# A change to a kernel

A Trainium2 kernel in raw Bass. Each change is traced through the code before it is run; then its result is given, and at the end why.

## The inputs

From the reference program:

~~~python
kernel_name = 'mk_xattn_ffn_d1_seqx_r2_a49de9'
~~~

The reference program's inputs, by name, type and shape:

~~~text
x: float32 [2, 2048, 512]
ctx_768: float32 [2, 77, 384]
L0_xattn_Wq: float32 [512, 512]
L0_xattn_Wk: float32 [384, 512]
L0_xattn_Wv: float32 [384, 512]
L0_xattn_Wo: float32 [512, 512]
L0_xattn_bo: float32 [512]
L0_ffn_gate_w: float32 [8, 512]
L0_ffn_w1: float32 [8, 512, 2048]
L0_ffn_w2: float32 [8, 2048, 512]
~~~

## The kernel

This version passes the check below. Parts that the changes do not touch are left out, as marked.

~~~python
import concourse.bass as bass
from concourse import mybir
from concourse.alu_op_type import AluOpType as ALU
from contextlib import ExitStack
F32 = mybir.dt.float32
F32R = mybir.dt.float32r
BF16 = mybir.dt.bfloat16
U32 = mybir.dt.uint32
ACT = mybir.ActivationFunctionType
AX = mybir.AxisListType
P = 128
B, S, D = 2, 2048, 512
H, HD = 8, 64
J, CK = 77, 384
E, F = 8, 2048
CAP = 2 * S // E
KD, KC, KF = D // P, CK // P, F // P
HJ = H * J
HALF = HJ // 2
MAIN, REST = 6 * J, 2 * J
PAIR = 2 * J
CH = [(c * P, min(P, HJ - c * P)) for c in range(-(-HJ // P))]
NCH = len(CH)
WC = NCH * P
TPB = 2
NT = S // P
NBLK = B * NT // TPB
COLS = B * E
CT = CAP // P
EPS = 1e-5
CAND = 3
ROUNDS = 15
NV = 5
def xattn_expert_choice(nc, x, ctx, wq, wk, wv, wo, bo, gate_w, w1, w2, out):
    xn2_rows = nc.dram_tensor("xn2_rows", (B * S, D), F32, kind="Internal").ap()
# ... lines 36 to 39 left out
    top = ExitStack()
    with top:
        def sb(scope, name, shape, dt=F32):
            return scope.enter_context(nc.sbuf_tensor(name, shape, dt))
        def sem(name):
            return top.enter_context(nc.semaphore(name))
        ident = sb(top, "ident", [P, P])
# ... lines 47 to 60 left out
        XB = sb(top, "XB", [P, 2, TPB, D])
        XN = sb(top, "XN", [P, TPB, D])
        xTh = sb(top, "xTh", [P, TPB, D], F32R)
        xTl = sb(top, "xTl", [P, TPB, D], F32R)
        st1 = sb(top, "st1", [P, TPB, 6])
        mv1 = sb(top, "mv1", [P, TPB, 2])
        rs1 = sb(top, "rs1", [P, TPB])
        ve1 = sb(top, "ve1", [P, TPB])
        nb1 = sb(top, "nb1", [P, TPB])
        rows_in = XB[:].rearrange("p b t d -> p (b t) d")
        assert 2 * TPB == CT
        ps = top.enter_context(nc.psum_tensor("ps", [P, 8, 512], F32))
        thr = sb(top, "thr", [P, E])
        cand = sb(top, "cand", [P, E, CAND])
        bits = sb(top, "bits", [P, E, CAND])
        kept = sb(top, "kept", [P, E, CAND])
# ... lines 77 to 99 left out
        G, GF = 4, KF // 4
# ... lines 101 to 105 left out
        AH = sb(attn, "AH", [P, B, KD, HJ], F32R)
        AL = sb(attn, "AL", [P, B, KD, HJ], F32R)
        BH = sb(attn, "BH", [P, B, NCH, D], F32R)
        BL = sb(attn, "BL", [P, B, NCH, D], F32R)
# ... lines 110 to 112 left out
        wq_sb = w1_raw[:, 1]
        wk_sb, wv_sb = w2_raw[:, 0, 0:KC], w2_raw[:, 1, 0:KC]
        wo_sb = w1_raw[:, 0]
        ctxT = sb(init, "ctxT", [P, KC, B, J])
        wqT = sb(init, "wqT", [P, KD, D])
        kx = sb(init, "kx", [P, B, KD, PAIR])
        vx = sb(init, "vx", [P, B, KD, WC])
# ... lines 120 to 122 left out
        c_const = sem("c_const")
        CONSTS = 9
        c_vx = sem("c_vx")
        d_ctx, d_gw, d_wk, d_wv, d_wq, d_wo, d_bo = (sem(f"d_{n}") for n in "ctx gw wk wv wq wo bo".split())
        p_ctxT = sem("p_ctxT")
        e_ctxT = sem("e_ctxT")
        p_kv = sem("p_kv")
        e_kv = sem("e_kv")
        p_wqT = sem("p_wqT")
        e_wqT = sem("e_wqT")
        p_fold = sem("p_fold")
        e_hi = sem("e_hi")
        e_lo = sem("e_lo")
        folds = [("A", b, dk) for b in range(B) for dk in range(KD)] + [("B", b, c) for b in range(B) for c in range(NCH)]
        def fold_bufs(n):
            kind, b, c = folds[n]
            pair = ps[:, 2 * (n % 4):2 * (n % 4) + 2, :]
            if kind == "A":
                src = pair[:, :, 0:HALF]
                hi, lo = (t[:, b, c, :].rearrange("p (h j) -> p h j", h=2) for t in (AH, AL))
            else:
                src = pair[:, 0, :]
                hi, lo = BH[:, b, c, :], BL[:, b, c, :]
            return src, hi, lo
        d_x = [sem(f"d_x{i}") for i in range(2)]
        d_xr = [sem(f"d_xr{i}") for i in range(2)]
        d_x1 = [sem(f"d_x1{i}") for i in range(2)]
        d_xn2 = [sem(f"d_xn2{i}") for i in range(2)]
# ... lines 151 to 153 left out
             "v_st1 v_mv1 g_ve1 g_rs1 g_nb1 a_xn p_xT a_xTh v_xTl p_s v_max v_nmax a_exp v_rec g_prob "
             "p_pT a_tails v_tails a_pTh v_pTl p_o g_xr v_x1 v_st2 v_mv2 g_ve2 g_rs2 g_nb2 a_xn2 p_xn2T a_xn2T p_g "
             "v_gmax v_gsub a_gexp v_gsum v_grec v_gate").split())
        def sp_setup(sp):
            sp.dma_start(ctx_sb[:], ctx.rearrange("b j c -> j b c")).then_inc(d_ctx, 16)
            sp.dma_start(gw_sb[:], gate_w).then_inc(d_gw, 16)
            sp.dma_start(XB[:, 0], x_blk[0]).then_inc(d_x[0], 16)
            sp.dma_start(wk_sb, wk.rearrange("(c p) n -> p c n", p=P)).then_inc(d_wk, 16)
            sp.dma_start(wv_sb, wv.rearrange("(c p) n -> p c n", p=P)).then_inc(d_wv, 16)
            sp.dma_start(wq_sb, wq.rearrange("(c p) n -> p c n", p=P)).then_inc(d_wq, 16)
            sp.dma_start(wo_sb, wo.rearrange("(c p) n -> p c n", p=P)).then_inc(d_wo, 16)
            for t in range(TPB):
                sp.dma_start(bo_rows[:, t, :], bo.partition_broadcast(P)).then_inc(d_bo, 16)
            sp.dma_start(XB[:, 1], x_blk[1]).then_inc(d_x[1], 16)
        def pool_setup(pool):
            pool.memset(ident[:], 0.0).then_inc(c_zero, 1)
            pool.wait_ge(c_zero, 1)
            pool.affine_select(out=ident[:], in_=ident[:], compare_op=ALU.not_equal, fill=1.0, base=0,
# ... lines 172 to 174 left out
            pool.affine_select(out=before_bf[:], in_=before_f[:], compare_op=ALU.is_gt, fill=0.0, base=0,
                               pattern=[[1, P]], channel_multiplier=-1).then_inc(c_const, 1)
            pool.memset(ones_bf[:], 1.0).then_inc(c_const, 1)
            pool.memset(eps_c[:], EPS).then_inc(c_const, 1)
            pool.memset(pow_c[:], -0.5).then_inc(c_const, 1)
            pool.memset(minus_c[:], -1.0).then_inc(c_const, 1)
            pool.iota(col_iota[:], pattern=[[1, P]], base=0, channel_multiplier=0,
                      allow_small_or_imprecise_dtypes=True).then_inc(c_const, 1)
            pool.iota(quarter_iota[:], pattern=[[1, CT]], base=0, channel_multiplier=0,
                      allow_small_or_imprecise_dtypes=True).then_inc(c_const, 1)
            pool.iota(part_iota[:], pattern=[[0, 1]], base=0, channel_multiplier=1,
                      allow_small_or_imprecise_dtypes=True).then_inc(c_const, 1)
            pool.iota(tile_iota[:], pattern=[[NT, B], [0, E], [1, NT]], base=0, channel_multiplier=0,
                      allow_small_or_imprecise_dtypes=True).then_inc(c_const, 1)
            pool.wait_ge(c_const, CONSTS)
            pool_rstd(pool, mv1, ve1, rs1, nb1, v_mv1, g_ve1, g_rs1, g_nb1, a_xn, 0)
            pool.memset(vx[:], 0.0).then_inc(c_vx, 1)
        def pe_setup(pe):
            pe.wait_ge(c_ident, 1)
# ... lines 194 to 210 left out
                                                ctxT[:, c, :, :].rearrange("p b j -> p (b j)"),
                                                start=(c == 0), stop=(c == KC - 1))
                last.then_inc(p_kv, 1)
                if w is wk_sb:
                    pe.wait_ge(a_xn, 1)
                    pe_xT()
            pe.wait_ge(d_wq, 16)
            pe.wait_ge(v_xTl, 1)
            for t in range(KD):
                bank = (0, 1, 6, 7)[t]
                for dk in range(KD):
                    last = nc.tensor.transpose(ps[:, bank, dk * P:(dk + 1) * P],
                                               wq_sb[:, dk, t * P:(t + 1) * P], ident[:])
            last.then_inc(p_wqT, 1)
            pe.wait_ge(c_const, CONSTS)
            pe.wait_ge(e_wqT, 1)
            pe.wait_ge(e_kv, 2)
            pe.wait_ge(d_wo, 16)
            for n, (kind, b, c) in enumerate(folds):
                if n >= 4:
                    pe.wait_ge(e_lo, n - 3)
                if kind == "A":
                    for t in range(KD):
                        last = nc.tensor.matmul(ps[:, 2 * (n % 4) + t // 2, (t % 2) * PAIR:(t % 2 + 1) * PAIR],
                                                wqT[:, t, c * P:(c + 1) * P], kx[:, b, t, :],
                                                start=True, stop=True)
                else:
                    lo, hi = c * P, (c + 1) * P
                    ts = [t for t in range(KD) if t * PAIR < hi and (t + 1) * PAIR > lo]
                    for t in ts:
                        last = nc.tensor.matmul(ps[:, 2 * (n % 4), :], vx[:, b, t, lo:hi], wo_sb[:, t, :],
                                                start=(t == ts[0]), stop=(t == ts[-1]))
                last.then_inc(p_fold, 1)
        def act_setup(act):
            act_normalise(act, XB[:, 0], rs1, nb1, XN, g_nb1, a_xn, 0)
            act_xTh(act, 0)
            for n in range(len(folds)):
                act.wait_ge(p_fold, n + 1)
                src, hi, _ = fold_bufs(n)
                nc.scalar.activation(hi, src, ACT.Copy).then_inc(e_hi, 1)
        def dve_setup(dve):
            nc.vector.memset(kx[:], 0.0)
            dve.wait_ge(p_ctxT, 1)
            nc.vector.tensor_copy(gwT[:].rearrange("p c e -> p (c e)"), ps[:, 1, 0:KD * E])
            nc.vector.tensor_copy(ctxT[:].rearrange("p c b j -> p (c b j)"),
                                  ps[:, 0, 0:KC * B * J]).then_inc(e_ctxT, 1)
            dve.wait_ge(d_x[0], 16)
            stats(XB[:, 0], st1, v_st1)
            dve.wait_ge(v_st1, 1)
            aggregate(st1, mv1, v_mv1)
            dve.wait_ge(e_ctxT, 1)
            dve.wait_ge(c_const, CONSTS)
            for m, (dst, step, bank) in enumerate(((kx, 0, 2), (vx, PAIR, 4))):
                dve.wait_ge(p_kv, m + 1)
                if m == 1:
                    dve.wait_ge(c_vx, 1)
                for t in range(KD):
                    for h in range(2):
                        at = step * t + h * J
                        last = nc.vector.tensor_copy(
                            dst[h * HD:(h + 1) * HD, :, t, at:at + J],
                            ps[h * HD:(h + 1) * HD, bank + t // 2,
                               (t % 2) * B * J:(t % 2 + 1) * B * J].rearrange("p (b j) -> p b j", b=B))
                last.then_inc(e_kv, 1)
                if m == 0:
                    dve_xTl(dve, 0)
            dve.wait_ge(p_wqT, 1)
            for t in range(KD):
                last = nc.vector.tensor_copy(wqT[:, t, :], ps[:, (0, 1, 6, 7)[t], :])
            last.then_inc(e_wqT, 1)
            for n in range(len(folds)):
                dve.wait_ge(e_hi, n + 1)
                src, hi, lo = fold_bufs(n)
                nc.vector.tensor_tensor(lo, src, hi.bitcast(F32), ALU.subtract).then_inc(e_lo, 1)
        init.close()
        tiles = ExitStack()
        XR = sb(tiles, "XR", [P, 2, TPB, D])
        PR = sb(tiles, "PR", [P, TPB, H, J])
        pTh = sb(tiles, "pTh", [P, TPB, NCH, P], F32R)
        pTl = sb(tiles, "pTl", [P, TPB, NCH, P], F32R)
        X1 = sb(tiles, "X1", [P, 2, TPB, D])
        XN2 = sb(tiles, "XN2", [P, 2, TPB, D])
        xn2T = sb(tiles, "xn2T", [P, TPB, D])
        st2 = sb(tiles, "st2", [P, TPB, 6])
        mv2 = sb(tiles, "mv2", [P, TPB, 2])
        rs2 = sb(tiles, "rs2", [P, TPB])
        ve2 = sb(tiles, "ve2", [P, TPB])
        nb2 = sb(tiles, "nb2", [P, TPB])
        nmax = sb(tiles, "nmax", [P, TPB, H])
        smax = sb(tiles, "smax", [P, TPB, H])
        ssum = sb(tiles, "ssum", [P, TPB * H])
        srec = sb(tiles, "srec", [P, TPB * H])
        gmax = sb(tiles, "gmax", [P, TPB])
        gexp = sb(tiles, "gexp", [P, TPB, E])
        gsub = sb(tiles, "gsub", [P, TPB, E])
        gsum = sb(tiles, "gsum", [P, TPB])
        grec = sb(tiles, "grec", [P, TPB])
        FIRST, LAST = -1, NBLK
        LOOP = (4, NBLK // B + 2)
        def steps(eng, body):
            for i in range(FIRST, LOOP[0]):
                body(i, i % 2, i // 2, lambda n: 0 <= n < NBLK)
            with eng.Fori(LOOP[0] // 2, LOOP[1] // 2, 1) as k:
                for u in range(2):
                    body(2 * k + u, u, k, lambda n: True)
            for i in range(LOOP[1], LAST + 1):
                body(i, i % 2, i // 2, lambda n: 0 <= n < NBLK)
        def transposed(i, has):
            return has(i + 1) and not at(i, -1)
        def tile_scores(t):
            return ps[:, 2 * t:2 * t + 2, 0:HALF].rearrange("p s (h j) -> p s h j", j=J)
        TAIL = CH[-1][1]
# ... lines 323 to 329 left out
        SLOTS = 3
        GATED = NBLK // B + 2
        CHOICE = GATED + ROUNDS // SLOTS
        def at(i, n):
            return isinstance(i, int) and i == n
        def round_at(i, slot):
            if not isinstance(i, int):
                return None
            k = (i - GATED) * SLOTS + slot - (SLOTS - 1)
            return k if 0 <= k < ROUNDS else None
        def choice(bank):
            inside, sums = ps[:, bank, 128:128 + E * NT], ps[:, bank, 256:256 + E * NT]
            return inside, sums, ps[:, bank, 384:384 + E * CAND], ps[:, bank, 416:416 + NV * CT]
        BANK = (0, 7)
        def round_bank(b, k):
            return BANK[1] if b == 1 else 0 if k % SLOTS == 0 else 3
        chained = [0]
        def link(ins):
            chained[0] += 1
            ins.then_inc(s_link, 1)
            nc.vector.wait_ge(s_link, chained[0])
        def u32(t):
            return t[:].bitcast(U32)
        def spread(t):
            return t[:].unsqueeze(2).broadcast_to([P, E, NT])
        def each_cand(t):
            return t.unsqueeze(2).broadcast_to([P, E, CAND])
        def dve_narrow(dve, b, k):
            n = b * ROUNDS + k + 1
            counts = choice(round_bank(b, k))[2].rearrange("p (e m) -> p e m", m=CAND)
            dve.wait_ge(s_tot, n)
            nc.vector.scalar_tensor_tensor(out=kept[:], in0=counts, scalar=float(CAP), in1=cand[:],
                                           op0=ALU.is_ge, op1=ALU.mult).then_inc(s_kept, 1)
            dve.wait_ge(s_kept, n)
            nc.vector.tensor_reduce(best[:], kept[:], AX.X, ALU.max).then_inc(s_best, 1)
            dve.wait_ge(s_best, n)
            nc.vector.tensor_tensor(thr[:], thr[:], best[:], ALU.max).then_inc(s_thr, 1)
        def dve_round(dve, b, k):
            n = b * ROUNDS + k + 1
            if k == 0:
                dve.wait_ge(v_gate, (b + 1) * (NBLK // B))
                if b == 0:
                    nc.vector.memset(chain[:], 1.0)
                    link(nc.vector.memset(hit[:, 0, 0, 0:1], 0.0))
                    nc.vector.memset(chain[:, :, 0:1], 0.0)
                for m in range(CAND):
                    nc.vector.memset(bits[:, :, m:m + 1], 2.0 ** (32 * m - 95))
                nc.vector.memset(thr[:], 0.0).then_inc(s_init, 1)
                dve.wait_ge(s_init, b + 1)
            else:
                dve_narrow(dve, b, k - 1)
                dve.wait_ge(s_thr, n - 1)
                dve.wait_ge(s_bits, n - 1)
            nc.vector.tensor_tensor(u32(cand), each_cand(u32(thr)), u32(bits), ALU.bitwise_or).then_inc(s_cand, 1)
            dve.wait_ge(s_cand, n)
            shape = [P, E, CAND, NT]
            nc.vector.tensor_tensor(hit[:], probs[:, b].unsqueeze(2).broadcast_to(shape),
                                    cand[:].unsqueeze(3).broadcast_to(shape), ALU.is_ge).then_inc(s_hit, 1)
            nc.vector.tensor_scalar(u32(bits), u32(bits), 2, None, ALU.logical_shift_right).then_inc(s_bits, 1)
            dve.wait_ge(s_hit, n)
            with nc.allow_low_precision(reason="counts up to 16 are exact in bfloat16"):
                nc.vector.tensor_reduce(cnt[:], hit[:].rearrange("p e m t -> p (e m) t"), AX.X,
                                        ALU.add).then_inc(s_cnt, 1)
        def pe_round(pe, b, k):
            pe.wait_ge(s_cnt, b * ROUNDS + k + 1)
            nc.tensor.matmul(choice(round_bank(b, k))[2], ones_bf[:], cnt[:], start=True, stop=True).then_inc(s_tot, 1)
        def dve_masks(dve, b):
            dve_narrow(dve, b, ROUNDS - 1)
            dve.wait_ge(s_thr, (b + 1) * ROUNDS)
            nc.vector.tensor_tensor(tied[:], probs[:, b], spread(thr), ALU.is_equal)
            link(nc.vector.tensor_tensor(above[:], probs[:, b], spread(thr), ALU.is_gt))
            with nc.allow_low_precision(reason="counts up to 16 are exact in bfloat16"):
                nc.vector.tensor_reduce(cnt[:, 0:E], above[:], AX.X, ALU.add).then_inc(s_mask, 1)
        def pe_before(pe, b, m):
            pe.wait_ge(s_mask, 2 * b + m + 1)
            inside, sums, counts, _ = choice(BANK[b])
            if m == 0:
                nc.tensor.matmul(counts[:, 0:E], ones_bf[:], cnt[:, 0:E], start=True, stop=True)
            flat = (tied, chosen)[m][:].rearrange("p c t -> p (c t)")
            nc.tensor.matmul(inside, before_bf[:], flat, start=True, stop=True)
            nc.tensor.matmul(sums, ones_bf[:], flat, start=True, stop=True).then_inc(s_before, 1)
        def dve_places(dve, b, m):
            dve.wait_ge(s_before, 2 * b + m + 1)
            inside, sums, _, _ = choice(BANK[b])
            link(nc.vector.tensor_tensor_scan(run[:].rearrange("p c t -> p (c t)"),
                                              chain[:].rearrange("p c t -> p (c t)"), sums, 0.0, ALU.mult, ALU.add))
            link(nc.vector.tensor_tensor(run2[:], run[:], sums.rearrange("p (c t) -> p c t", t=NT), ALU.subtract))
            nc.vector.tensor_tensor(place[:], run2[:], inside.rearrange("p (c t) -> p c t", t=NT),
                                    ALU.add).then_inc(s_placed, 1)
            dve.wait_ge(s_placed, 2 * b + m + 1)
        def dve_chosen(dve, b):
            dve.wait_ge(s_before, 2 * b + 1)
            nc.vector.tensor_scalar(room[:], choice(BANK[b])[2][:, 0:E], -1.0, float(CAP), ALU.mult, ALU.add)
            dve_places(dve, b, 0)
            link(nc.vector.tensor_tensor(q1[:], place[:], spread(room), ALU.is_lt))
            link(nc.vector.tensor_tensor(q2[:], q1[:], tied[:], ALU.mult))
            nc.vector.tensor_tensor(chosen[:], q2[:], above[:], ALU.add).then_inc(s_mask, 1)
        def dve_gate_parts(b):
            prob = probs[:, b]
            link(nc.vector.tensor_copy(gp[0][:], prob))
            link(nc.vector.tensor_tensor(rest1[:], prob, gp[0][:], ALU.subtract))
            link(nc.vector.tensor_copy(gp[1][:], rest1[:]))
            link(nc.vector.tensor_tensor(rest2[:], rest1[:], gp[1][:], ALU.subtract))
            link(nc.vector.tensor_copy(gp[2][:], rest2[:]))
        def dve_rows(dve, b):
            link(nc.vector.tensor_scalar(q1[:], place[:], float(P), None, ALU.is_ge))
            link(nc.vector.scalar_tensor_tensor(out=q2[:], in0=place[:], scalar=float(2 * P), in1=q1[:],
                                                op0=ALU.is_ge, op1=ALU.add))
            link(nc.vector.scalar_tensor_tensor(out=quarter[:], in0=place[:], scalar=float(3 * P), in1=q2[:],
                                                op0=ALU.is_ge, op1=ALU.add))
            link(nc.vector.scalar_tensor_tensor(out=q1[:], in0=quarter[:], scalar=float(-P), in1=place[:],
                                                op0=ALU.mult, op1=ALU.add))
            link(nc.vector.scalar_tensor_tensor(out=q2[:], in0=q1[:], scalar=1.0, in1=chosen[:],
                                                op0=ALU.add, op1=ALU.mult))
            link(nc.vector.tensor_scalar(row[:, b], q2[:], -1.0, None, ALU.add))
# ... lines 445 to 447 left out
            def each(t):
                return t.unsqueeze(2).broadcast_to(shape)
# ... lines 450 to 462 left out
        def dve_one_hot(c):
            shape = [P, NT, P]
            nc.vector.tensor_tensor(hot[:], rows_flat[:, bass.ds(c * NT, NT)].unsqueeze(2).broadcast_to(shape),
                                    col_iota[:].unsqueeze(1).broadcast_to(shape), ALU.is_equal).then_inc(h_hot, 1)
        def pe_lookup(pe, c, bank):
            pe.wait_ge(h_hot, c + 1)
            for t in range(NT):
                last = nc.tensor.matmul(choice(bank)[3], hot[:, t, :],
                                        vals_flat[:, bass.ds(c * (NT * NV * CT) + t * NV * CT, NV * CT)],
                                        start=(t == 0), stop=(t == NT - 1))
            last.then_inc(h_used, 1)
        def dve_found(dve, c, bank):
            dve.wait_ge(h_used, c + 1)
            nc.vector.tensor_copy(found[:].rearrange("p v q -> p (v q)"), choice(bank)[3]).then_inc(h_found, 1)
            dve.wait_ge(h_found, c + 1)
            nc.vector.tensor_tensor(fsum[:], found[:, 2, :], found[:, 3, :], ALU.add).then_inc(h_fsum, 1)
            nc.vector.scalar_tensor_tensor(out=flat_idx[:, bass.ds(c * CT, CT)], in0=found[:, 1, :], scalar=float(P),
                                           in1=found[:, 0, :], op0=ALU.mult, op1=ALU.add)
            dve.wait_ge(h_fsum, c + 1)
            nc.vector.tensor_tensor(flat_gate[:, bass.ds(c * CT, CT)], fsum[:], found[:, 4, :],
                                    ALU.add).then_inc(h_idx, 1)
# ... lines 484 to 494 left out
        def passed(eng, sem, value):
            eng.wait_ge(sem, value)
            eng.sem_inc(f_passed, 1)
        def sp_weights(sp, i, e, g, wait):
            a, b = w1_g[e, :, :, g * GF * P:(g + 1) * GF * P], w2_g[e, :, g * GF:(g + 1) * GF, :]
            if wait:
                passed(sp, f_w2l, i * KF + (g - 1) * GF)
            sp.dma_start(w1_raw[:, g % 2], a).then_inc(f_raw[g % 2], 16)
            sp.dma_start(w2_raw[:, g % 2], b).then_inc(f_raw[g % 2], 16)
        def sp_attention(sp):
# ... lines 505 to 531 left out
            def has_(has, n):
                return has(n) if isinstance(n, int) else True
            def early(i, n, k):
                return n >= k if isinstance(n, int) else True
            for i in range(-2, 4):
                if i == -1:
                    sp.wait_ge(p_fold, len(folds))
                step(i, i % 2, i // 2, lambda n: 0 <= n < NBLK)
            with sp.Fori(2, NBLK // 2 - 2, 1) as k:
# ... lines 541 to 548 left out
        def pool_rstd(pool, mv, ve, rs, nb, ready, mid, scaled, done, used, n):
            pool.wait_ge(ready, n + 1)
            if not isinstance(n, int) or n > 0:
                pool.wait_ge(used, n)
            pool.tensor_tensor(nb[:], mv[:, :, 0], minus_c[:], ALU.mult)
            pool.tensor_tensor(ve[:], mv[:, :, 1], eps_c[:], ALU.add).then_inc(mid, 1)
            pool.wait_ge(mid, n + 1)
            pool.tensor_tensor(rs[:], ve[:], pow_c[:], ALU.pow).then_inc(scaled, 1)
            pool.wait_ge(scaled, n + 1)
            pool.tensor_tensor(nb[:], nb[:], rs[:], ALU.mult).then_inc(done, 1)
# ... lines 559 to 575 left out
        def pool_attention(pool):
            def step(i, u, half, has):
                if has(i - 1):
                    if at(i, 1):
                        pool.wait_ge(d_bo, 16 * TPB)
                    pool.wait_ge(d_xr[1 - u], 16 * half + 16 * u)
                    pool.tensor_tensor(XR[:, 1 - u], XR[:, 1 - u], bo_rows[:], ALU.add).then_inc(g_xr, 1)
                if at(i, NBLK):
                    pool_gather(pool, 0, True)
# ... lines 585 to 588 left out
                if has(i):
                    for t in range(TPB):
                        pool.wait_ge(v_rec, 2 * i + t + 1)
                        over = srec[:, t * H:(t + 1) * H].unsqueeze(2).broadcast_to([P, H, J])
                        pool.tensor_tensor(PR[:, t], PR[:, t], over, ALU.mult).then_inc(g_prob, 1)
            steps(pool, step)
        def act_gate_exp(act, n):
            act.wait_ge(v_gsub, n + 1)
            nc.scalar.activation(gexp[:], gsub[:], ACT.Exp).then_inc(a_gexp, 1)
        def act_xn2T(act, n):
            act.wait_ge(p_xn2T, n + 1)
            nc.scalar.activation(xn2T[:], ps[:, 6:8, :], ACT.Copy).then_inc(a_xn2T, 1)
        def act_normalise(act, src, rs, nb, dst, ready, done, n):
            act.wait_ge(ready, n + 1)
            for t in range(TPB):
                last = nc.scalar.activation(dst[:, t, :], src[:, t, :], ACT.Identity, bias=nb[:, t:t + 1],
                                            scale=rs[:, t:t + 1])
            last.then_inc(done, 1)
        def act_xTh(act, n):
            act.wait_ge(p_xT, n + 1)
            nc.scalar.activation(xTh[:], ps[:, 6:8, :], ACT.Copy).then_inc(a_xTh, 1)
        def act_attention(act):
            def exp(i, t):
                act.wait_ge(v_nmax, 2 * i + t + 1)
                for h in range(H):
                    last = nc.scalar.activation(PR[:, t, h, :], tile_scores(t)[:, h // 4, h % 4, :], ACT.Exp,
                                                bias=nmax[:, t, h:h + 1], scale=HD ** -0.5,
                                                accum_out=ssum[:, t * H + h:t * H + h + 1])
                last.then_inc(a_exp, 1)
            def step(i, u, half, has):
                if has(i - 1):
                    act.wait_ge(p_pT, i)
                    nc.scalar.activation(pTh[0:TAIL, :, NCH - 1, :], tails, ACT.Copy).then_inc(a_tails, 1)
                    nc.scalar.activation(pTh[:, :, 0:NCH - 1, :],
                                         ps[:, 6:8, :].rearrange("p t (c q) -> p t c q", q=P),
                                         ACT.Copy).then_inc(a_pTh, 1)
                if has(i - 3):
                    act_gate_exp(act, i - 3)
                if has(i):
                    exp(i, 0)
                if transposed(i, has):
                    act_xTh(act, i + 1)
                if has(i - 2):
                    if not isinstance(i, int) or i >= 4:
                        act.wait_ge(d_xn2[u], 16 * half - 16)
                    act_normalise(act, X1[:, u], rs2, nb2, XN2[:, u], g_nb2, a_xn2, i - 2)
                if has(i):
                    exp(i, 1)
                if has(i + 2):
                    act_normalise(act, XB[:, u], rs1, nb1, XN, g_nb1, a_xn, i + 2)
                if has(i - 2) and not at(i, NBLK):
                    act_xn2T(act, i - 2)
            steps(act, step)
        def stats(src, st, done):
            for t in range(TPB):
                last = nc.vector.bn_stats(st[:, t, :], src[:, t, :])
            last.then_inc(done, 1)
        def aggregate(st, mv, done):
            for t in range(TPB):
                last = nc.vector.bn_aggr(mv[:, t, :], st[:, t, :])
            last.then_inc(done, 1)
        def dve_gate_scores(dve, n, scores):
            dve.wait_ge(p_g, n + 1)
            nc.vector.tensor_reduce(gmax[:], scores, AX.X, ALU.max).then_inc(v_gmax, 1)
            dve.wait_ge(v_gmax, n + 1)
            nc.vector.tensor_tensor(gsub[:], scores, gmax[:].unsqueeze(2).broadcast_to([P, TPB, E]),
                                    ALU.subtract).then_inc(v_gsub, 1)
        def dve_gate(dve, n):
            dve.wait_ge(a_gexp, n + 1)
            nc.vector.tensor_reduce(gsum[:], gexp[:], AX.X, ALU.add).then_inc(v_gsum, 1)
            dve.wait_ge(v_gsum, n + 1)
            nc.vector.reciprocal(grec[:], gsum[:]).then_inc(v_grec, 1)
            dve.wait_ge(v_grec, n + 1)
            b, pair = n // (NBLK // B), n % (NBLK // B) if isinstance(n, int) else n & (NBLK // B - 1)
            flat = probs[:].rearrange("p b e t -> p (b e t)")
            for t in range(TPB):
                to = b * (E * NT) + pair * TPB + t
                last = nc.vector.tensor_scalar(flat[:, bass.ds(to, E, step=NT)], gexp[:, t, :],
                                               grec[:, t:t + 1], None, ALU.mult)
            last.then_inc(v_gate, 1)
        def dve_x1(dve, n, u, stored):
            dve.wait_ge(p_o, n + 1)
            dve.wait_ge(g_xr, n + 1)
            if stored is not None:
                dve.wait_ge(d_x1[u], stored)
            nc.vector.tensor_tensor(X1[:, u], ps[:, 4:6, :], XR[:, u], ALU.add).then_inc(v_x1, 1)
        def dve_xTl(dve, n):
            dve.wait_ge(a_xTh, n + 1)
            nc.vector.tensor_tensor(xTl[:], ps[:, 6:8, :], xTh[:].bitcast(F32), ALU.subtract).then_inc(v_xTl, 1)
        def dve_attention(dve):
            def maximum(i, t):
                dve.wait_ge(p_s, 2 * i + t + 1)
                nc.vector.tensor_reduce(smax[:, t, :].rearrange("p (s h) -> p s h", s=2), tile_scores(t),
                                        AX.X, ALU.max).then_inc(v_max, 1)
                dve.wait_ge(v_max, 2 * i + t + 1)
                nc.vector.tensor_scalar(nmax[:, t, :], smax[:, t, :], -HD ** -0.5, None,
                                        ALU.mult).then_inc(v_nmax, 1)
            def step(i, u, half, has):
# ... lines 687 to 691 left out
                if has(i - 1):
                    dve.wait_ge(a_tails, i)
                    nc.vector.tensor_tensor(pTl[0:TAIL, :, NCH - 1, :], tails,
                                            pTh[0:TAIL, :, NCH - 1, :].bitcast(F32),
                                            ALU.subtract).then_inc(v_tails, 1)
                    dve.wait_ge(a_pTh, i)
                    nc.vector.tensor_tensor(pTl[:, :, 0:NCH - 1, :],
                                            ps[:, 6:8, :].rearrange("p t (c q) -> p t c q", q=P),
                                            pTh[:, :, 0:NCH - 1, :].bitcast(F32), ALU.subtract).then_inc(v_pTl, 1)
                if round_at(i, 1) is not None:
                    dve_round(dve, 0, round_at(i, 1))
# ... lines 703 to 732 left out
                if has(i):
                    maximum(i, 1)
                if has(i + 2):
                    aggregate(st1, mv1, v_mv1)
                if has(i - 3):
                    dve_gate(dve, i - 3)
                if transposed(i, has):
                    dve_xTl(dve, i + 1)
                if has(i):
                    for t in range(TPB):
                        dve.wait_ge(a_exp, 2 * i + t + 1)
                        nc.vector.reciprocal(srec[:, t * H:(t + 1) * H],
                                             ssum[:, t * H:(t + 1) * H]).then_inc(v_rec, 1)
                if round_at(i, 2) is not None:
                    dve_round(dve, 0, round_at(i, 2))
                if at(i, GATED + 1):
                    dve_gate_parts(0)
                if at(i, CHOICE):
                    dve_chosen(dve, 0)
# ... lines 752 to 758 left out
        def pe_xT():
            for t in range(TPB):
                for dk in range(KD):
                    last = nc.tensor.transpose(ps[:, 6 + t, dk * P:(dk + 1) * P],
                                               XN[:, t, dk * P:(dk + 1) * P], ident[:])
            last.then_inc(p_xT, 1)
        def pe_gate(scores):
            for t in range(TPB):
                for dk in range(KD):
                    last = nc.tensor.matmul(scores[:, t, :], xn2T[:, t, dk * P:(dk + 1) * P], gwT[:, dk, :],
                                            start=(dk == 0), stop=(dk == KD - 1))
            last.then_inc(p_g, 1)
        def pe_xn2T(u):
            for t in range(TPB):
                for dk in range(KD):
                    last = nc.tensor.transpose(ps[:, 6 + t, dk * P:(dk + 1) * P],
                                               XN2[:, u, t, dk * P:(dk + 1) * P], ident[:])
            last.then_inc(p_xn2T, 1)
        def pe_attention(pe):
            def three(psum, pairs, **kw):
                n = len(pairs)
                for k, (wh, wl, mh, ml) in enumerate(pairs):
                    nc.tensor.matmul(psum, wh, mh, start=(k == 0), stop=False, **kw)
                    nc.tensor.matmul(psum, wh, ml, start=False, stop=False, **kw)
                    last = nc.tensor.matmul(psum, wl, mh, start=False, stop=(k == n - 1), **kw)
                return last
            def second_norm(i, u, has):
                pe.wait_ge(a_xn2, i - 1)
                if has(i + 1):
                    pe.wait_ge(v_xTl, i + 2)
                pe_xn2T(u)
            def step(i, u, half, has):
# ... lines 791 to 794 left out
                if has(i - 1):
# ... lines 796 to 798 left out
                    elif has(i):
                        pe.wait_ge(v_xTl, i + 1)
                    flat = PR[:].rearrange("p t h j -> p (t h j)")
                    for t in range(TPB):
# ... lines 803 to 808 left out
                if has(i - 3):
                    pe.wait_ge(a_xn2T, i - 2)
                    pe_gate(gate_sc)
                if round_at(i, 0) is not None:
                    pe_round(pe, 0, round_at(i, 0))
                if at(i, 0):
                    pe.wait_ge(e_lo, len(folds))
                if has(i):
                    pe.wait_ge(v_xTl, i + 1)
                    if isinstance(i, int):
                        batch = i // (NBLK // B)
                        base = [batch * KD * HJ + dk * HJ for dk in range(KD)]
                    else:
# ... lines 822 to 832 left out
                            last = three(ps[:, 2 * t + part, 0:HALF],
                                         [(xTh[:, t, dk * P:(dk + 1) * P], xTl[:, t, dk * P:(dk + 1) * P],
                                           fh[:, bass.ds(base[dk] + part * HALF, HALF)],
                                           fl[:, bass.ds(base[dk] + part * HALF, HALF)])
                                          for dk in range(KD)])
                        last.then_inc(p_s, 1)
                if transposed(i, has):
                    pe.wait_ge(a_xn, i + 2)
                    if has(i - 1):
                        pe.wait_ge(v_pTl, i)
                    pe_xT()
                if has(i - 1):
                    pe.wait_ge(v_pTl, i)
                    if has(i - 2):
                        pe.wait_ge(v_x1, i - 1)
                    n = i - 1
                    if isinstance(n, int):
                        batch = n // (NBLK // B)
                        base = [(batch * NCH + c) * D for c in range(NCH)]
# ... lines 852 to 855 left out
                    for t in range(TPB):
# ... lines 857 to 862 left out
                        if t == 0 and at(i, CHOICE):
                            pe.wait_ge(a_exp, 2 * i + 1)
                            pe_before(pe, 0, 0)
                        if t == 0 and at(i, CHOICE + 1):
# ... lines 867 to 885 left out
        Y = sb(ffn, "Y", [P, CT, D])
        flat_eTh = eTh[:].rearrange("p b k n -> p (b k n)")
        flat_eTl = eTl[:].rearrange("p b k n -> p (b k n)")
        EB = KD * CAP
        def columns(eng, body):
            body(0, True)
            body(1, True)
            with eng.Fori(2, COLS - 1, 1) as i:
                body(i, True)
            body(COLS - 1, False)
        LOOKUP = 3
        ROUNDS_AT = tuple(q for q in range(3, 5 + KF) if not KF <= q < KF + LOOKUP)[:ROUNDS]
        CHOICE_AT = ROUNDS_AT[-1] + 1
        assert len(ROUNDS_AT) == ROUNDS
        TURNS = tuple(range(KF // 2, KF, 2))
        def sp_experts(sp):
            for g in range(2, G):
                sp_weights(sp, 0, 0, g, True)
            with sp.Fori(1, COLS, 1) as i:
                for g in range(G):
                    sp_weights(sp, i, i & (E - 1), g, True)
# ... lines 907 to 928 left out
        def act_experts(act):
            def weights(i, f, wait1, wait2):
                g, j = divmod(f, GF)
                if j == 0:
                    act.wait_ge(f_raw[g % 2], 64 * i + 32 * (g // 2 + 1))
                if wait1 is not None:
                    act.wait_ge(f_up, wait1)
                nc.scalar.activation(w1h[:, f % SLOTS1], w1_raw[:, g % 2, :, j * P:(j + 1) * P],
                                     ACT.Copy).then_inc(f_w1h, 1)
                if wait2 is not None:
                    act.wait_ge(f_down, wait2)
                nc.scalar.activation(w2h[:, f % SLOTS2], w2_raw[:, g % 2, j, :], ACT.Copy).then_inc(f_w2h, 1)
            def token_chunk(i, k, bank):
                act.wait_ge(f_tr, i * KD + k + 1)
                half = (i & 1) * EB
                nc.scalar.activation(flat_eTh[:, bass.ds(half + k * CAP, CAP)], ps[:, bank, :],
                                     ACT.Copy).then_inc(f_eTh, 1)
# ... lines 946 to 983 left out
            def weights(f, n):
                g, j = divmod(f, GF)
                dve.wait_ge(f_w1h, n + 1)
                nc.vector.tensor_tensor(w1l[:, f % SLOTS1], w1_raw[:, g % 2, :, j * P:(j + 1) * P],
                                        w1h[:, f % SLOTS1].bitcast(F32), ALU.subtract).then_inc(f_w1l, 1)
                dve.wait_ge(f_w2h, n + 1)
                nc.vector.tensor_tensor(w2l[:, f % SLOTS2], w2_raw[:, g % 2, j, :],
                                        w2h[:, f % SLOTS2].bitcast(F32), ALU.subtract).then_inc(f_w2l, 1)
            def token_chunk(i, k, bank):
                dve.wait_ge(f_eTh, i * KD + k + 1)
                at = bass.ds((i & 1) * EB + k * CAP, CAP)
                nc.vector.tensor_tensor(flat_eTl[:, at], ps[:, bank, :], flat_eTh[:, at].bitcast(F32),
                                        ALU.subtract).then_inc(f_eTl, 1)
# ... lines 997 to 1048 left out
            def transposes(i, k, bank):
                if k == 0:
                    pe.wait_ge(f_rows, 16 * CT * (i + 1))
                if bank == 6:
                    pe.wait_ge(f_eTl, i * KD + k)
                for c in range(CT):
                    last = nc.tensor.transpose(ps[:, bank, c * P:(c + 1) * P],
                                               rows_in[:, c, k * P:(k + 1) * P], ident[:])
                last.then_inc(f_tr, 1)
# ... lines 1058 to 1073 left out
            def down(i, f):
                pe.wait_ge(f_h, i * KF + f + 1)
                pe.wait_ge(f_w2l, i * KF + f + 1)
                for c in range(CT):
                    th, tl = (t[:, f % 4, c * P:(c + 1) * P] for t in (hh, hl))
                    wh, wl = w2h[:, f % SLOTS2, :], w2l[:, f % SLOTS2, :]
                    nc.tensor.matmul(ps[:, c, :], th, wh, start=(f == 0), stop=False)
                    nc.tensor.matmul(ps[:, c, :], th, wl, start=False, stop=False)
                    last = nc.tensor.matmul(ps[:, c, :], tl, wh, start=False, stop=(f == KF - 1))
                    if f == KF - 1 and c < CT - 1:
                        last.then_inc(f_out, 1)
                last.then_inc(f_down, 1)
# ... lines 1086 to 1123 left out
            def _(sp):
                sp_setup(sp)
                sp_attention(sp)
                sp_experts(sp)
            @block.gpsimd
            def _(pool):
                pool_setup(pool)
                pool_attention(pool)
                pool_experts(pool)
            @block.scalar
            def _(act):
                act_setup(act)
                act_attention(act)
                act_experts(act)
            @block.vector
            def _(dve):
                dve_setup(dve)
                dve_attention(dve)
                dve_experts(dve)
            @block.tensor
            def _(pe):
                pe_setup(pe)
                pe_attention(pe)
                pe_experts(pe)
        ffn.close()
_INS = ['x', 'ctx_768', 'L0_xattn_Wq', 'L0_xattn_Wk', 'L0_xattn_Wv', 'L0_xattn_Wo', 'L0_xattn_bo', 'L0_ffn_gate_w',
        'L0_ffn_w1', 'L0_ffn_w2']
def kernel(**inputs):
# ... lines 1152 to 1157 left out
    for name in _INS:
        a = _np.ascontiguousarray(inputs[name])
        arrays[f"in_{name}_dram"] = a
        args.append(nc.dram_tensor(f"in_{name}_dram", a.shape, _mybir.dt.from_np(a.dtype), kind="ExternalInput").ap())
    out = nc.dram_tensor("out_dram", (B, S, D), _mybir.dt.float32, kind="ExternalOutput").ap()
# ... lines 1163 to 1166 left out
~~~

## The check

Each version is built for the chip and then run in the instruction-level simulator with its race detector on. The run must end, and the outputs must be finite and agree with the reference within bounds. A version can fail by a data race, a semaphore race, a deadlock, NaN or inf, wrong values, a read of memory that it has not written, or a refusal by the build. The simulator fills memory that was never written with NaN and refuses most reads of bytes that still belong to an earlier tile.

## Change 1, to the kernel above

~~~diff
--- before.py
+++ after.py
@@ -129,19 +129,20 @@
         p_kv = sem("p_kv")
         e_kv = sem("e_kv")
         p_wqT = sem("p_wqT")
-        e_wqT = sem("e_wqT")
+        e_wqT = [sem(f"e_wqT{i}") for i in range(2)]
         p_fold = sem("p_fold")
         e_hi = sem("e_hi")
         e_lo = sem("e_lo")
+        WQ_BANKS = (0, 1, 6, 7)
+        NA = B * KD
         folds = [("A", b, dk) for b in range(B) for dk in range(KD)] + [("B", b, c) for b in range(B) for c in range(NCH)]
         def fold_bufs(n):
             kind, b, c = folds[n]
-            pair = ps[:, 2 * (n % 4):2 * (n % 4) + 2, :]
             if kind == "A":
-                src = pair[:, :, 0:HALF]
+                src = ps[:, 2 * (n % 4):2 * (n % 4) + 2, 0:HALF]
                 hi, lo = (t[:, b, c, :].rearrange("p (h j) -> p h j", h=2) for t in (AH, AL))
             else:
-                src = pair[:, 0, :]
+                src = ps[:, 4 + n % 4, :]
                 hi, lo = BH[:, b, c, :], BL[:, b, c, :]
             return src, hi, lo
         d_x = [sem(f"d_x{i}") for i in range(2)]
@@ -157,10 +158,10 @@
         def sp_setup(sp):
             sp.dma_start(ctx_sb[:], ctx.rearrange("b j c -> j b c")).then_inc(d_ctx, 16)
             sp.dma_start(gw_sb[:], gate_w).then_inc(d_gw, 16)
+            sp.dma_start(wk_sb, wk.rearrange("(c p) n -> p c n", p=P)).then_inc(d_wk, 16)
             sp.dma_start(XB[:, 0], x_blk[0]).then_inc(d_x[0], 16)
-            sp.dma_start(wk_sb, wk.rearrange("(c p) n -> p c n", p=P)).then_inc(d_wk, 16)
+            sp.dma_start(wq_sb, wq.rearrange("(c p) n -> p c n", p=P)).then_inc(d_wq, 16)
             sp.dma_start(wv_sb, wv.rearrange("(c p) n -> p c n", p=P)).then_inc(d_wv, 16)
-            sp.dma_start(wq_sb, wq.rearrange("(c p) n -> p c n", p=P)).then_inc(d_wq, 16)
             sp.dma_start(wo_sb, wo.rearrange("(c p) n -> p c n", p=P)).then_inc(d_wo, 16)
             for t in range(TPB):
                 sp.dma_start(bo_rows[:, t, :], bo.partition_broadcast(P)).then_inc(d_bo, 16)
@@ -214,40 +215,51 @@
                 if w is wk_sb:
                     pe.wait_ge(a_xn, 1)
                     pe_xT()
-            pe.wait_ge(d_wq, 16)
-            pe.wait_ge(v_xTl, 1)
+                    pe.wait_ge(d_wq, 16)
+                    for t in range(KD):
+                        if t == KD // 2:
+                            pe.wait_ge(v_xTl, 1)
+                        for dk in range(KD):
+                            last = nc.tensor.transpose(ps[:, WQ_BANKS[t], dk * P:(dk + 1) * P],
+                                                       wq_sb[:, dk, t * P:(t + 1) * P], ident[:])
+                        last.then_inc(p_wqT, 1)
+            pe.wait_ge(c_const, CONSTS)
+            pe.wait_ge(e_kv, 1)
             for t in range(KD):
-                bank = (0, 1, 6, 7)[t]
-                for dk in range(KD):
-                    last = nc.tensor.transpose(ps[:, bank, dk * P:(dk + 1) * P],
-                                               wq_sb[:, dk, t * P:(t + 1) * P], ident[:])
-            last.then_inc(p_wqT, 1)
-            pe.wait_ge(c_const, CONSTS)
-            pe.wait_ge(e_wqT, 1)
-            pe.wait_ge(e_kv, 2)
-            pe.wait_ge(d_wo, 16)
-            for n, (kind, b, c) in enumerate(folds):
-                if n >= 4:
-                    pe.wait_ge(e_lo, n - 3)
-                if kind == "A":
-                    for t in range(KD):
-                        last = nc.tensor.matmul(ps[:, 2 * (n % 4) + t // 2, (t % 2) * PAIR:(t % 2 + 1) * PAIR],
-                                                wqT[:, t, c * P:(c + 1) * P], kx[:, b, t, :],
-                                                start=True, stop=True)
-                else:
-                    lo, hi = c * P, (c + 1) * P
-                    ts = [t for t in range(KD) if t * PAIR < hi and (t + 1) * PAIR > lo]
-                    for t in ts:
-                        last = nc.tensor.matmul(ps[:, 2 * (n % 4), :], vx[:, b, t, lo:hi], wo_sb[:, t, :],
-                                                start=(t == ts[0]), stop=(t == ts[-1]))
-                last.then_inc(p_fold, 1)
+                pe.wait_ge(e_wqT[t % 2], t // 2 + 1)
+            for n in range(NA):
+                pe_fold(pe, n)
+        def pe_fold(pe, n):
+            kind, b, c = folds[n]
+            if n >= 4:
+                pe.wait_ge(e_lo, n - 3)
+            if kind == "A":
+                for t in range(KD):
+                    last = nc.tensor.matmul(ps[:, 2 * (n % 4) + t // 2, (t % 2) * PAIR:(t % 2 + 1) * PAIR],
+                                            wqT[:, t, c * P:(c + 1) * P], kx[:, b, t, :], start=True, stop=True)
+            else:
+                lo, hi = c * P, (c + 1) * P
+                ts = [t for t in range(KD) if t * PAIR < hi and (t + 1) * PAIR > lo]
+                for t in ts:
+                    last = nc.tensor.matmul(fold_bufs(n)[0], vx[:, b, t, lo:hi], wo_sb[:, t, :],
+                                            start=(t == ts[0]), stop=(t == ts[-1]))
+            last.then_inc(p_fold, 1)
+        def act_fold(act, n):
+            act.wait_ge(p_fold, n + 1)
+            src, hi, _ = fold_bufs(n)
+            nc.scalar.activation(hi, src, ACT.Copy).then_inc(e_hi, 1)
+        def dve_fold(dve, n):
+            dve.wait_ge(e_hi, n + 1)
+            src, hi, lo = fold_bufs(n)
+            nc.vector.tensor_tensor(lo, src, hi.bitcast(F32), ALU.subtract).then_inc(e_lo, 1)
         def act_setup(act):
             act_normalise(act, XB[:, 0], rs1, nb1, XN, g_nb1, a_xn, 0)
             act_xTh(act, 0)
-            for n in range(len(folds)):
-                act.wait_ge(p_fold, n + 1)
-                src, hi, _ = fold_bufs(n)
-                nc.scalar.activation(hi, src, ACT.Copy).then_inc(e_hi, 1)
+            for t in range(0, KD, 2):
+                act.wait_ge(p_wqT, t + 1)
+                nc.scalar.activation(wqT[:, t, :], ps[:, WQ_BANKS[t], :], ACT.Copy).then_inc(e_wqT[0], 1)
+            for n in range(NA):
+                act_fold(act, n)
         def dve_setup(dve):
             nc.vector.memset(kx[:], 0.0)
             dve.wait_ge(p_ctxT, 1)
@@ -274,23 +286,14 @@
                 last.then_inc(e_kv, 1)
                 if m == 0:
                     dve_xTl(dve, 0)
-            dve.wait_ge(p_wqT, 1)
-            for t in range(KD):
-                last = nc.vector.tensor_copy(wqT[:, t, :], ps[:, (0, 1, 6, 7)[t], :])
-            last.then_inc(e_wqT, 1)
-            for n in range(len(folds)):
-                dve.wait_ge(e_hi, n + 1)
-                src, hi, lo = fold_bufs(n)
-                nc.vector.tensor_tensor(lo, src, hi.bitcast(F32), ALU.subtract).then_inc(e_lo, 1)
+                    for t in range(1, KD, 2):
+                        dve.wait_ge(p_wqT, t + 1)
+                        nc.vector.tensor_copy(wqT[:, t, :], ps[:, WQ_BANKS[t], :]).then_inc(e_wqT[1], 1)
+            for n in range(NA):
+                dve_fold(dve, n)
         init.close()
         tiles = ExitStack()
-        XR = sb(tiles, "XR", [P, 2, TPB, D])
         PR = sb(tiles, "PR", [P, TPB, H, J])
-        pTh = sb(tiles, "pTh", [P, TPB, NCH, P], F32R)
-        pTl = sb(tiles, "pTl", [P, TPB, NCH, P], F32R)
-        X1 = sb(tiles, "X1", [P, 2, TPB, D])
-        XN2 = sb(tiles, "XN2", [P, 2, TPB, D])
-        xn2T = sb(tiles, "xn2T", [P, TPB, D])
         st2 = sb(tiles, "st2", [P, TPB, 6])
         mv2 = sb(tiles, "mv2", [P, TPB, 2])
         rs2 = sb(tiles, "rs2", [P, TPB])
@@ -305,6 +308,12 @@
         gsub = sb(tiles, "gsub", [P, TPB, E])
         gsum = sb(tiles, "gsum", [P, TPB])
         grec = sb(tiles, "grec", [P, TPB])
+        XR = sb(tiles, "XR", [P, 2, TPB, D])
+        pTh = sb(tiles, "pTh", [P, TPB, NCH, P], F32R)
+        pTl = sb(tiles, "pTl", [P, TPB, NCH, P], F32R)
+        X1 = sb(tiles, "X1", [P, 2, TPB, D])
+        XN2 = sb(tiles, "XN2", [P, 2, TPB, D])
+        xn2T = sb(tiles, "xn2T", [P, TPB, D])
         FIRST, LAST = -1, NBLK
         LOOP = (4, NBLK // B + 2)
         def steps(eng, body):
@@ -626,13 +635,17 @@
                     act_gate_exp(act, i - 3)
                 if has(i):
                     exp(i, 0)
+                if at(i, 0):
+                    exp(i, 1)
+                    for n in range(NA, len(folds)):
+                        act_fold(act, n)
                 if transposed(i, has):
                     act_xTh(act, i + 1)
                 if has(i - 2):
                     if not isinstance(i, int) or i >= 4:
                         act.wait_ge(d_xn2[u], 16 * half - 16)
                     act_normalise(act, X1[:, u], rs2, nb2, XN2[:, u], g_nb2, a_xn2, i - 2)
-                if has(i):
+                if has(i) and not at(i, 0):
                     exp(i, 1)
                 if has(i + 2):
                     act_normalise(act, XB[:, u], rs1, nb1, XN, g_nb1, a_xn, i + 2)
@@ -676,6 +689,11 @@
             dve.wait_ge(a_xTh, n + 1)
             nc.vector.tensor_tensor(xTl[:], ps[:, 6:8, :], xTh[:].bitcast(F32), ALU.subtract).then_inc(v_xTl, 1)
         def dve_attention(dve):
+            def reciprocals(i):
+                for t in range(TPB):
+                    dve.wait_ge(a_exp, 2 * i + t + 1)
+                    nc.vector.reciprocal(srec[:, t * H:(t + 1) * H],
+                                         ssum[:, t * H:(t + 1) * H]).then_inc(v_rec, 1)
             def maximum(i, t):
                 dve.wait_ge(p_s, 2 * i + t + 1)
                 nc.vector.tensor_reduce(smax[:, t, :].rearrange("p (s h) -> p s h", s=2), tile_scores(t),
@@ -736,13 +754,14 @@
                     aggregate(st1, mv1, v_mv1)
                 if has(i - 3):
                     dve_gate(dve, i - 3)
+                if at(i, 0):
+                    reciprocals(i)
+                    for n in range(NA, len(folds)):
+                        dve_fold(dve, n)
                 if transposed(i, has):
                     dve_xTl(dve, i + 1)
-                if has(i):
-                    for t in range(TPB):
-                        dve.wait_ge(a_exp, 2 * i + t + 1)
-                        nc.vector.reciprocal(srec[:, t * H:(t + 1) * H],
-                                             ssum[:, t * H:(t + 1) * H]).then_inc(v_rec, 1)
+                if has(i) and not at(i, 0):
+                    reciprocals(i)
                 if round_at(i, 2) is not None:
                     dve_round(dve, 0, round_at(i, 2))
                 if at(i, GATED + 1):
@@ -812,7 +831,7 @@
                 if round_at(i, 0) is not None:
                     pe_round(pe, 0, round_at(i, 0))
                 if at(i, 0):
-                    pe.wait_ge(e_lo, len(folds))
+                    pe.wait_ge(e_lo, NA)
                 if has(i):
                     pe.wait_ge(v_xTl, i + 1)
                     if isinstance(i, int):
@@ -836,6 +855,12 @@
                                            fl[:, bass.ds(base[dk] + part * HALF, HALF)])
                                           for dk in range(KD)])
                         last.then_inc(p_s, 1)
+                if at(i, 0):
+                    pe.wait_ge(e_kv, 2)
+                    pe.wait_ge(d_wo, 16)
+                    for n in range(NA, len(folds)):
+                        pe_fold(pe, n)
+                    pe.wait_ge(e_lo, len(folds))
                 if transposed(i, has):
                     pe.wait_ge(a_xn, i + 2)
                     if has(i - 1):
~~~

### Trace

1. The diff, in order.
- `e_wqT` becomes two semaphores. `WQ_BANKS` = (0, 1, 6, 7) and `NA` = 8 are named.
- `fold_bufs`: A folds keep the bank pair 2*(n%4), B folds move to bank 4 + n%4.
- `sp_setup`: the wk load moves before x, the wq load before wv.
- `pe_setup`: the wq transposes move after `pe_xT()`, inside the wk branch, with one `p_wqT` increment per t. `e_kv` 2 and `d_wo` give way to `e_kv` 1. Only folds 0 to 7 stay.
- `act_setup`: ACT evacuates wqT t = 0, 2, then A folds. `dve_setup`: DVE evacuates t = 1, 3 under `m == 0`, then A folds.
- Tiles scope: `PR` and the small tensors come first, `XR`, `pTh`, `X1` and the rest later.
- ACT step 0: both exps, then B folds. DVE step 0: reciprocals, then B folds.
- PE step 0: `e_lo` >= 8 before the scores, then `e_kv` 2, `d_wo`, folds 8 to 17, and `e_lo` 18.

2. Semaphores of wqT. ACT waits `p_wqT` 1 and 3 and raises `e_wqT[0]` to 2. DVE waits 2 and 4 and raises `e_wqT[1]` to 2. PE waits `e_wqT[t % 2]` >= t // 2 + 1, which gives 1, 1, 2, 2. Each semaphore has one incrementing engine, so no foreign increment can meet a wait. Counts agree.

3. Banks of the wq transposes. t = 0, 1 go to banks 0, 1. The earlier data there is read by DVE before `e_ctxT`; the PE wait on it lies in the omitted part of `pe_setup`, though the wk matmuls read ctxT and precede these transposes. `pe.wait_ge(v_xTl, 1)` stands at t == 2, and `v_xTl` follows `a_xTh`, so both readers are done. Closed on what is printed.

4. Do the new DVE waits form a cycle? DVE needs `p_wqT` 2 and 4 before its m = 1 copies. PE issues those transposes before the wv matmuls and needs from DVE only `v_xTl` 1, raised just before, and earlier results. `dve_xTl` needs `a_xTh`, which needs `p_xT`, which needs `a_xn`, none of them behind m = 1. The load order wk, x, wq, wv serves this. No cycle.

5. Operands. The ACT copy reads one fp32 PSUM bank [P, 512] and writes fp32 wqT in SBUF. The Trainium skill's PSUM page allows ScalarE to read PSUM, so this is legal. A B fold's matmul output is `ps[:, 4 + n % 4, :]`, 512 fp32, exactly one bank.

6. PSUM of the A folds, now started after `pe.wait_ge(e_kv, 1)`. `pe_fold` writes `ps[:, 2 * (n % 4) + t // 2, ...]`: n = 0 banks 0, 1; n = 1 banks 2, 3; n = 2 banks 4, 5; n = 3 banks 6, 7. `if n >= 4: pe.wait_ge(e_lo, n - 3)` gives n = 0 to 3 no wait of their own.
Old contents: banks 0, 1, 6, 7 are released by the four `e_wqT` waits. Banks 2, 3 hold the k product, read by DVE for `kx` at m = 0, released by `e_kv` 1.
Banks 4, 5: `(vx, PAIR, 4)` makes DVE read `ps[h * HD:(h + 1) * HD, bank + t // 2, ...]`, banks 4 and 5, at m = 1. `last.then_inc(e_kv, 1)` of m = 1, value 2, reports that.

7. Could another wait cover those reads? DVE order is: m = 0 copies (`e_kv` = 1), `dve_xTl`, wqT t = 1 and t = 3 (`e_wqT[1]` = 2), then `dve.wait_ge(p_kv, 2)`, `dve.wait_ge(c_vx, 1)`, eight copies from banks 4, 5, `e_kv` = 2, then `dve_fold(0)`. The increment of `e_wqT[1]` to 2 precedes the m = 1 copies. `e_wqT[0]` comes from ACT, which has no dependence on them. `c_const` >= 9 comes from Pool before its vx memset. So after the wv matmuls PE can pass all its waits with no m = 1 copy done.
Folds 0, 1 and 2 are then four matmuls each with no wait. Fold 2 writes banks 4, 5, all 128 partitions, columns 0 to 307 of each. The reads cover columns (t % 2) * 154 to (t % 2) * 154 + 153, the same columns.
The first fold needing DVE's later work is n = 4, with `e_lo` >= 1, which DVE raises only after the vx copies. That is too late for fold 2. The replaced code's `pe.wait_ge(e_kv, 2)` stood before all folds and now stands only in step 0.
The A folds do not read vx, so the wait looks like a mere operand wait, but it also released the bank pair. Here the write-after-read on banks 4, 5 is unordered. The PSUM page says such a TensorE write against a VectorE read in one bank and quadrant is not arbitrated by the chip and raises a collision.

8. The remaining A folds. n = 4 to 7 wait `e_lo` 1 to 4, and each pair is free once hi and lo of the fold four earlier are taken. `e_lo` follows `e_hi`, so both readers are covered.

9. B folds in step 0. Scores occupy banks 0 to 3, B folds banks 4 to 7. `pe.wait_ge(e_lo, NA)` before the scores covers banks 4 to 7 as well. n = 8..11 take banks 4..7, n = 12 takes bank 4 after `e_lo` 9, and n = 17 takes bank 5 after `e_lo` 14. `e_lo` 18 is waited for before `pe_xT()` reuses banks 6, 7. `act_xTh` and `dve_xTl` stand after their folds, matching PE's order.

10. SBUF overlay with live `vx`. PR takes 2*8*77*4 = 4928 bytes and the small tensors about 500. In front of kx stand ctxT (1848) and wqT (8192), so under stack placement the tensors written in step 0 land on dead data. Their writers follow `p_s`, hence PE's fold reads of wqT. XR is guarded on SP by `sp.wait_ge(p_fold, len(folds))` at i == -1.

11. Could that SP guard deadlock, now that `p_fold` 18 arrives in step 0? DVE step 0 aggregates block 2, whose load would have to precede the guard. SP's body is left out. SP starts at -2, one trip before the guard, which fits loading block 2 there, but this is not settled by printed lines.

12. Weighing. Step 7 is a printed, complete gap: PE fold 2 writes banks 4, 5 with no order against DVE's vx copies. It arises in setup, before step 0, so it comes ahead of any effect of step 11. Bad vx values could follow, but the race detector meets the unordered accesses first. The forecast is a data race on PSUM banks 4 and 5.

Verdict before the run: it fails with a data race (chance of passing: 4 in 100).

### Result

The version failed with a data race.

~~~text
PsumBankConflict: PSUM bank conflict (core 0): DVE READ(ps) and the earlier PE WRITE(ps) both use PSUM bank 4, partitions 0-31, and nothing orders them: the earlier instruction is PE instruction #68 and engine DVE is only synchronized with PE instructions through #58.
Prior Instruction I-3950 :  PE Matmult out=[dt.float32@ps_set+2202:[[4096, 128], [1, 154]]] in=[dt.float32@kx_set+154:[[1232, 128], [1, 154]], dt.float32@wqT_set+768:[[2048, 128], [1, 128]]] start_tensor_calc=True stop_tensor_calc=True tile_size=(128, 128) tile_position=(0, 0) 
Current Instruction I-1893 : DVE TensorCopy wait:S[c_vx]>=1 out=[dt.float32@vx_set:[[5120, 64], [2560, 2], [1, 77]]] in=[dt.float32@ps_set+2048:[[4096, 64], [1, 154]]] 
~~~

## Trying a fix

Step 7 already found this fault. PE's earlier write, #68, is the Matmult into ps+2202, bank 4, from wqT and kx: fold 2. DVE's current read is the vx copy from ps+2048, waiting `c_vx`. DVE is synchronised with PE only through #58.

~~~diff
--- before.py
+++ after.py
@@ -229,4 +229,6 @@
                 pe.wait_ge(e_wqT[t % 2], t // 2 + 1)
             for n in range(NA):
+                if n == 2:
+                    pe.wait_ge(e_kv, 2)
                 pe_fold(pe, n)
         def pe_fold(pe, n):
~~~

Fold 2, the first writer of banks 4 and 5, now follows all eight vx copies. Folds 0 and 1 keep their early start, and fold 3 is covered by `e_wqT`. The new wait needs `p_kv` 2, `c_vx` and the wqT evacuations, none of them behind fold 2, so it closes no cycle. The remaining risk is hidden until now: SP's left-out loads around the `p_fold` guard, and the step 0 overlay. Passing is likely. Chance of passing: 79 in 100.

The patched version failed with a data race.

~~~text
RaceCondition: Single-core race (core 0)
WRITE(hf) without proper synchronization with prior op READ(nb2) which is Activation instruction #427, but this WRITE is only synchronized with Activation instructions through #423.
Prior Instruction I-1290 : ACT Activation wait:S[g_nb2]>=16 out=[dt.float32@XN2_set+1024:[[2048, 128], [1, 512]]] in=[dt.float32@X1_set+1024:[[2048, 128], [1, 512]], dt.float32@nb2_set:[[2, 128], [1, 1]], dt.float32@rs2_set:[[2, 128], [1, 1]], 0] func=ActivationFunctionType.Identity 
Current Instruction I-1295 : ACT Activation wait:S[f_up]>=2 out=[dt.float32@hf_set+512:[[1024, 128], [1, 512]]] in=[dt.float32@ps_set+2560:[[4096, 128], [1, 512]], 0, 1, 0] func=ActivationFunctionType.Gelu  update:S[f_gelu]++1
~~~

### A second try, on top of the first

The first try's fault is gone, and a second one that it hid now shows. ACT #427 reads `nb2` to normalise into `XN2`; the current Gelu writes hf+512, the second 512-element slot of `hf`, synchronised with ACT only through #423. `hf` belongs to left-out code, likely the ffn scope, and reuses `nb2`'s bytes. The change set this off by placing the small tensors straight after `PR`. With start 0, `nb2` moved from a little above 43840 down to a little above 4928 bytes. The neighbours `rs2`, `gsub` and `gexp` moved too and likely share the hazard. A repair must return all small tensors to their old addresses while `PR` stays first. Putting the large tensors next does so: only `PR` and `XR` swap. A wait at the Gelu would rest on left-out code.

~~~diff
--- before.py
+++ after.py
@@ -297,4 +297,10 @@
         tiles = ExitStack()
         PR = sb(tiles, "PR", [P, TPB, H, J])
+        XR = sb(tiles, "XR", [P, 2, TPB, D])
+        pTh = sb(tiles, "pTh", [P, TPB, NCH, P], F32R)
+        pTl = sb(tiles, "pTl", [P, TPB, NCH, P], F32R)
+        X1 = sb(tiles, "X1", [P, 2, TPB, D])
+        XN2 = sb(tiles, "XN2", [P, 2, TPB, D])
+        xn2T = sb(tiles, "xn2T", [P, TPB, D])
         st2 = sb(tiles, "st2", [P, TPB, 6])
         mv2 = sb(tiles, "mv2", [P, TPB, 2])
@@ -311,10 +317,4 @@
         gsum = sb(tiles, "gsum", [P, TPB])
         grec = sb(tiles, "grec", [P, TPB])
-        XR = sb(tiles, "XR", [P, 2, TPB, D])
-        pTh = sb(tiles, "pTh", [P, TPB, NCH, P], F32R)
-        pTl = sb(tiles, "pTl", [P, TPB, NCH, P], F32R)
-        X1 = sb(tiles, "X1", [P, 2, TPB, D])
-        XN2 = sb(tiles, "XN2", [P, 2, TPB, D])
-        xn2T = sb(tiles, "xn2T", [P, TPB, D])
         FIRST, LAST = -1, NBLK
         LOOP = (4, NBLK // B + 2)
~~~

The sizes before the small tensors sum to 43840 bytes again, so `hf` meets `nb2` no longer. In step 0 `smax`, `nmax`, `ssum` and `srec` must miss live `vx`: `ctxT`, `wqT`, `kx` and `vx` end at 35448, leaving 8392 bytes for left-out tensors. `PR` still ends before `kx`, which starts at 10040 or later. The total is unchanged. `XR` differs from its old place and could meet a later expert write, but the failing run had it only a few hundred bytes higher. Passing is likely. Chance of passing: 82 in 100.

The patched version passed the check.

The run confirms both patches together: neither fault shows and nothing deadlocks; a chip was not tried. The first patch orders fold 2 after the vx copies. The second adds no order between the normalise and the Gelu: it moves `nb2` off the bytes of `hf`. Where `hf` is placed stands in left-out lines, so only the passing run shows that they no longer meet. Folds 2 and 3 give up starting before the vx copies, and the small tensors give up their place behind `PR`. PE's second `e_kv` wait in step 0 is now redundant. "A repair must return all small tensors" claims too much: the message names only `nb2`. That `hf` lies in the ffn scope was a guess at left-out lines.

## Why change 1 failed

Two rules decide the case. The first is in the code: a quadrant of a PSUM bank may be rewritten only once its last reader on another engine is ordered before the writer. Before the change, `pe.wait_ge(e_kv, 2)` stood ahead of every fold and gave that order.

The second comes from the race detector: bytes of a closed scope may be rewritten only by an instruction ordered after their last reader, even when both run on ACT. Before the change, `nb2` lay behind the large tensors, at an address where the check found no such meeting.

The Trainium skill's PSUM page says a TensorE write and a VectorE read of one bank and quadrant at the same time are not arbitrated, raise a collision error, and that colliding reads mostly get wrong data. Even without a same-cycle meeting, fold 2 could overwrite values not yet copied. A chip could be harmed (not run).

The trace in hindsight. The forecast was right for the first failure. Steps 6 and 7 decided it and hold: "value 2, reports that" names the missing release, and "fold 2 writes banks 4, 5" names the writer. Step 10 weighed the new tile order only against the setup tensors beneath it. It did not ask what later tensors would reuse the same bytes, and there the second fault lay. Step 11 left a deadlock open, resting on the left-out body of `sp_attention`. The patched version keeps the guard at `i == -1` and the B folds in PE's step 0, and it passed, so that deadlock does not occur. Step 3 leaned on an omitted wait in `pe_setup`; no run reported a fault there.

To carry over. When a wait is moved later because its data operand is needed later, list every PSUM bank whose readers that wait also released, and check the first new writer of each bank. When tensors of a scope are reordered, check the late readers and writers of each moved tensor against the scopes that reuse its bytes afterwards, as well as those before.
